# A change to a kernel

A Trainium2 kernel in raw Bass. Each change is traced through the code before it is run; then its result is given, and at the end why.

## The inputs

The reference program's inputs, by name, type and shape:

~~~text
L0_attn_hidden_states: float32 [4, 512, 128]
L0_attn_Wq: float32 [128, 128]
L0_attn_bq: float32 [128]
L0_attn_Wqa: float32 [128, 16]
L0_attn_bqa: float32 [16]
L0_attn_Wk: float32 [128, 128]
L0_attn_bk: float32 [128]
L0_attn_Wka: float32 [128, 16]
L0_attn_bka: float32 [16]
L0_attn_Wt: float32 [128, 128]
L0_attn_bt: float32 [128]
L0_ffn_w_gate: float32 [352, 128]
L0_ffn_w_up: float32 [352, 128]
L0_ffn_w_down: float32 [128, 352]
L0_c: float32 [4, 128]
L0_wmod: float32 [128, 768]
L1_attn_W_in: float32 [2, 512, 128]
L1_attn_conv_w: float32 [2, 256, 4]
L1_attn_conv_b: float32 [2, 256]
L1_attn_W_x: float32 [2, 40, 256]
L1_attn_W_dt: float32 [2, 256, 8]
L1_attn_b_dt: float32 [2, 256]
L1_attn_A_log: float32 [2, 256, 16]
L1_attn_D: float32 [2, 256]
L1_attn_W_out: float32 [2, 128, 256]
L1_ffn_router_w: float32 [8, 128]
L1_ffn_w1: float32 [8, 128, 512]
L1_ffn_b1: float32 [8, 512]
L1_ffn_w2: float32 [8, 512, 128]
L1_ffn_b2: float32 [8, 128]
L1_c: float32 [4, 128]
L1_wmod: float32 [128, 768]
~~~

## The kernel

This version passes the check below. Parts that the changes do not touch are left out, as marked.

~~~python
from contextlib import ExitStack
import numpy as np
import concourse.bass as bass
from concourse import mybir
ALU = mybir.AluOpType
ACT = mybir.ActivationFunctionType
AX = mybir.AxisListType.X
F32 = mybir.dt.float32
BF16 = mybir.dt.bfloat16
U32 = mybir.dt.uint32
P = 128
B, S, D = 4, 512, 128
TB = S // P
NT = B * TB
T = B * S
H = 16
DH = D // H
SCALE = 1.0 / DH ** 0.5
LN_EPS = 1e-5
GATE_MIN = 0.25
FF = 352
QB = 16
QMAX = 6.0
ROUND = 2.0 ** 22
ROUND_LOW = 2.0 ** 22 + 1.0
TIE_DOWN = 1.0 - 2.0 ** -24
L = 2
DI = 2 * D
IC = DI // P
NS = 16
KC = 4
DR = 8
E = 8
HID = 512
HC = HID // P
CAP = max(1, int(S * 2.0 / E) + 1)
V_CT = 0
V_BQ = V_CT + 2 * B
V_BK = V_BQ + 1
V_BQA = V_BK + 1
V_BKA = V_BQA + 1
V_CW = V_BKA + 1
V_CB = V_CW + L * IC * KC
V_BDT = V_CB + L * IC
V_AL = V_BDT + L * IC
V_DV = V_AL + L * IC * NS
NV = V_DV + L * IC
def turns(engine, count):
    yield 0
    with engine.Fori(1, count) as i:
        yield i
def after(engine, semaphore, value):
    if not isinstance(value, int) or value > 0:
        engine.wait_ge(semaphore, value)
class Chain:
    def __init__(self, engine, sem):
        self.engine, self.sem, self.count = engine, sem, 0
    def mark(self, ins):
        ins.then_inc(self.sem, 1)
        self.count += 1
        return self.count
    def need(self, value):
        self.engine.wait_ge(self.sem, value)
    def link(self, ins):
        self.need(self.mark(ins))
def adaln_kernel(nc, x_in, vecs_in, bt_in, b2_in, w_mod_in, w_attn_in, w_ffn_in, w_in_in, w_x_in, w_dt_in,
                 w_out_in, w_router_in, b1_in, w1_in, w2_in, out):
    with ExitStack() as ctx:
        def sb(name, shape, dt=F32):
            return ctx.enter_context(nc.sbuf_tensor(name, shape, dt))
        def sem(name):
            return ctx.enter_context(nc.semaphore(name))
        ps = ctx.enter_context(nc.psum_tensor("ps", [P, 8, 512], F32))
        ident = sb("ident", [P, P])
        ones = sb("ones", [P, P])
        vecs = sb("vecs", [P, NV])
        eps = sb("eps", [P, 1])
        bt_row = sb("bt_row", [1, D])
        w_mod = sb("w_mod", [P, 2, 6 * D])
        w_attn = sb("w_attn", [P, 5, D])
        x_tok = sb("x_tok", [P, NT, D])
        xn = sb("xn", [P, NT, D])
        hT = sb("hT", [P, T])
        silu_c = sb("silu_c", [P, 2 * B])
        mod_cols = sb("mod_cols", [P, 6, B])
# ... lines 86 to 104 left out
        NQW = 6 * D + FF
# ... lines 106 to 121 left out
        KD = [P, P, FF - 2 * P]
        def x_flat(b):
            return x4[:, b % 2, :, :].rearrange("p t d -> p (t d)")
        def hid_flat(pair):
            return hid[:, pair % 2, :, :].rearrange("p t f -> p (t f)")
# ... lines 127 to 135 left out
        SP = S + KC - 1
        XD, DTP = [4, 5], 6
# ... lines 138 to 154 left out
        DT_AT = [4, 8, 12]
        LAG = 3
        SHARE = [3, 6, 9, 12, 15]
        NORMAL = [n for n in range(NS) if n not in SHARE]
        ROWS_AHEAD, INC_AHEAD, OUT_AT, Y_AT, SKIP_AT = 3, 3, 5, 2, 8
        DA_BUF = {n: i % 2 for i, n in enumerate(NORMAL)}
        HS_BUF = [n % 3 for n in range(NS - 1)] + [1]
# ... lines 162 to 164 left out
        YS, DBU, DAP, BB, CB, OUT = 0, 2, 4, 6, 7, 6
        def shares(n):
            return sum(m < n for m in SHARE)
        def normals(n):
            return n - shares(n)
        def rows_before(n):
            return n + sum(m < n + ROWS_AHEAD for m in SHARE)
        ROWS = NS + len(SHARE)
        def since(buf, n):
            return next(d for d in range(1, NS + 1) if buf.get((n - d) % NS) == buf[n])
        HS_SINCE = [since(dict(enumerate(HS_BUF)), n) for n in range(NS)]
        DA_SINCE = {n: since(DA_BUF, n) for n in NORMAL} | {n: since({m: 0 for m in SHARE}, n) for n in SHARE}
        MULT_SINCE = {n: since({m: 0 for m in NORMAL}, n) for n in NORMAL}
        INC_SINCE = {n: since({m: i % 2 for i, m in enumerate(SHARE)}, n) for n in SHARE}
        BE = B * E
        SLOTS = CAP - 1
# ... lines 181 to 190 left out
        top_at = sb("top_at", [BE, 8], U32)
        last_at = sb("last_at", [BE, 1])
        token_no = dbu[0:BE, 1, 0, :]
        chosen = dbu[0:BE, 1, 1, :]
        slot_be = hs_all[0:BE, 0:S]
        slot_rows = hs_all[0:BE, S:S + S // 2].bitcast(BF16)
        gate_rest = hs_all[0:BE, 2 * S:3 * S]
        gate_mid = hs_all[0:BE, 3 * S:3 * S + S // 2].bitcast(BF16)
        gate_parts = bc_parts[:, 0, :]
        end_w = hc_all[0:2 * BE, 0:S]
        end_rhs = q_mag[0:2 * BE, 0:B * D].rearrange("p (b d) -> p b d", b=B)
        own_batch = sb("own_batch", [BE, B])
        slot_tok = w_attn[:, 2, :].rearrange("p (t n) -> p t n", t=TB)
        last_tok = w_attn[:, 3, :].rearrange("p (t n) -> p t n", t=TB)
        slot_no = sb("slot_no", [P, P])
        slot_of = sb("slot_of", [P, 1])
        pick = big[:, 0:2 * TB * P].rearrange("p (k t n) -> p k t n", k=2, t=TB)
        place = big[:, 1024:1024 + 2 * S].rearrange("p (k s) -> p k s", k=2)
        xn_b = big[:, 2048:2048 + TB * D].rearrange("p (t d) -> p t d", t=TB)
        xg = big[:, 2560:2560 + 2 * P].rearrange("p (k n) -> p k n", k=2)
        gelu = big[:, 3072:3072 + HC * P].rearrange("p (c n) -> p c n", c=HC)
        y_slots = big[:, 3584:3584 + 2 * D].rearrange("p (k d) -> p k d", k=2)
        xl = big[:, 4096:4096 + BE].rearrange("p (b e) -> p b e", b=B)
        hl = big[:, 4128:4128 + BE * HC].rearrange("p (f b) -> p f b", b=B)
        yl = big[:, 4256:4256 + BE].rearrange("p (b e) -> p b e", b=B)
        gated_sum = big[:, 4608:4608 + S].rearrange("p (t d) -> p t d", t=TB)
        gate_rows = big[:, 5632:5632 + S]
        mod_b = sb("mod_b", [P, 2])
        ACC, SLOT, GATE, XG, HH, YY, XL, HL = range(8)
        ld_vec, ld_mod, ld_x, ld_attn, ld_bt = sem("ld_vec"), sem("ld_mod"), sem("ld_x"), sem("ld_attn"), sem("ld_bt")
        consts = sem("consts")
# ... lines 222 to 226 left out
        stat_ready, std_ready, xn_ready = sem("stat_ready"), sem("std_ready"), sem("xn_ready")
# ... lines 228 to 238 left out
        ld_mamba = sem("ld_mamba")
        a_exp, a_ready = sem("a_exp"), sem("a_ready")
        LN = ["m_in", "m_u0", "m_z", "m_conv", "m_u", "m_xd", "m_dtl", "m_hi", "m_r1", "m_mid", "m_lo", "m_dtp",
              "m_abs", "m_pos", "m_ln", "m_dt", "m_dtu"]
        sems = [{n: sem(f"{n}_{l}") for n in LN} for l in range(L)]
        c_bb, c_cb, c_bs, c_inc, c_da, c_cs, c_bm, c_scan, c_hc, c_sum, c_y, c_out, c_h = (sem(n) for n in (
            "c_bb", "c_cb", "c_bs", "c_inc", "c_da", "c_cs", "c_bm", "c_scan", "c_hc", "c_sum", "c_y", "c_out", "c_h"))
        pad_ready, decay_zero, diag_ready = sem("pad_ready"), sem("decay_zero"), sem("diag_ready")
        m_back, m_x = sem("m_back"), sem("m_x")
        ld_moe = sem("ld_moe")
        ld_w = sem("ld_w")
        e_rt, e_sh, e_exp, e_s, e_str = (sem(n) for n in ("e_rt", "e_sh", "e_exp", "e_s", "e_str"))
        e_slot, e_slot_tr, e_slot_tok, e_gate, e_hi, e_rest, e_mid, e_lo, e_end = (sem(n) for n in (
            "e_slot", "e_slot_tr", "e_slot_tok", "e_gate", "e_hi", "e_rest", "e_mid", "e_lo", "e_end"))
        last_pe, last_act, l_b1, l_yT, l_end = (sem(n) for n in ("last_pe", "last_act", "l_b1", "l_yT", "l_end"))
        e_gate_rows = sem("e_gate_rows")
        e_batch, e_pick, e_gather, e_xg, e_rows, e_place, e_h, e_g, e_y, e_ye, e_scatter, e_sum, e_drain, e_x = (
            sem(n) for n in ("e_batch", "e_pick", "e_gather", "e_xg", "e_rows", "e_place", "e_h", "e_g", "e_y", "e_ye",
                             "e_scatter", "e_sum", "e_drain", "e_x"))
        dve_chain, pool_chain = sem("dve_chain"), sem("pool_chain")
        stored = sem("stored")
        block = ctx.enter_context(nc.Block())
        def vec(col, n=1):
            return vecs[:, col:col + n]
        @block.sync
        def _(sp):
            sp.dma_start(vecs[:], vecs_in).then_inc(ld_vec, 16)
            sp.dma_start(w_mod[:], w_mod_in).then_inc(ld_mod, 16)
            sp.dma_start(x_tok[:], x_in).then_inc(ld_x, 16)
            sp.dma_start(w_attn[:], w_attn_in).then_inc(ld_attn, 16)
            sp.dma_start(bt_row[:], bt_in).then_inc(ld_bt, 16)
            sp.dma_start(w_ffn[:], w_ffn_in).then_inc(ld_ffn, 16)
            for dst, src in ((w_in, w_in_in), (w_x, w_x_in), (w_dt, w_dt_in), (w_out, w_out_in)):
                sp.dma_start(dst[:], src).then_inc(ld_mamba, 16)
            sp.wait_ge(f_wtr, 1)
            for dst, src in ((w_router[:], w_router_in), (b1[:], b1_in), (end_rhs[0:BE], b2_in)):
                sp.dma_start(dst, src).then_inc(ld_moe, 16)
            sp.wait_ge(c_y, L * B)
            for half in range(2):
                es = slice(half * E // 2, (half + 1) * E // 2)
                sp.dma_start(w1[:, es, :], w1_in[:, es, :]).then_inc(ld_w, 16)
                sp.dma_start(w2[:, es, :, :], w2_in[:, es, :, :]).then_inc(ld_w, 16)
            for b in range(B):
                sp.wait_ge(e_x, b + 1)
                sp.dma_start(out[:, b * TB:(b + 1) * TB, :], x_tok[:, b * TB:(b + 1) * TB, :]).then_inc(stored, 16)
            sp.wait_ge(stored, 16 * B)
        @block.gpsimd
        def _(pool):
            chain = Chain(pool, pool_chain)
            nc.gpsimd.memset(ones[:], 1.0).then_inc(consts, 1)
            nc.gpsimd.memset(eps[:], LN_EPS).then_inc(consts, 1)
            pool.wait_ge(consts, 2)
            nc.gpsimd.affine_select(out=ident[:], in_=ones[:], compare_op=ALU.is_equal, fill=0.0, base=0,
                                    pattern=[[-1, P]], channel_multiplier=1).then_inc(consts, 1)
            nc.gpsimd.iota(slot_no[:], pattern=[[1, P]], base=1, channel_multiplier=0, allow_small_or_imprecise_dtypes=True)
            nc.gpsimd.iota(slot_of[:], pattern=[[0, 1]], base=1, channel_multiplier=1, allow_small_or_imprecise_dtypes=True)
            nc.gpsimd.memset(row_sel[:], 0.0).then_inc(consts, 1)
            for part in range(3):
                pool.wait_ge(consts, 4 + part)
                nc.gpsimd.affine_select(out=row_sel[:], in_=row_sel[:], compare_op=ALU.not_equal, fill=1.0,
                                        base=-2 * NS * part, pattern=[[-1, 2 * NS], [0, P]],
                                        channel_multiplier=1).then_inc(consts, 1)
            def blocks(ap):
                return ap.rearrange("p (n q) -> p n q", q=QB)
            def divide(q, k, buf, slot):
                n = buf.shape[1] // QB
                pool.wait_ge(q["q_scale"], k + 1)
                nc.gpsimd.tensor_tensor(blocks(buf), blocks(buf), q_inv[:, slot, 0:n].unsqueeze(2).to_broadcast([P, n, QB]),
                                        ALU.mult).then_inc(q["q_divided"], 1)
            def rescale(q, k, buf, mag, slot):
                n = buf.shape[1] // QB
                pool.wait_ge(q["q_rounded"], k + 1)
                nc.gpsimd.tensor_tensor(blocks(buf), blocks(mag), q_scale[:, slot, 0:n].unsqueeze(2).to_broadcast([P, n, QB]),
                                        ALU.mult).then_inc(q["q_done"], 1)
            def modulate_x(b):
                pool.wait_ge(f_xn, b + 1)
                chain.link(nc.gpsimd.tensor_tensor(x4[:, b % 2, :, :], x4[:, b % 2, :, :],
                                                   scale_b[:, b, :].unsqueeze(1).to_broadcast([P, TB, D]), ALU.mult))
                nc.gpsimd.tensor_tensor(x4[:, b % 2, :, :], x4[:, b % 2, :, :],
                                        shift_b[:, b, :].unsqueeze(1).to_broadcast([P, TB, D]), ALU.add).then_inc(f_h, 1)
            divide(q_x, 0, w_ffn[:], 0)
            rescale(q_x, 0, w_ffn[:], q_mag[:], 0)
            modulate_x(0)
            divide(q_x, 1, x_flat(0), 0)
            rescale(q_x, 1, x_flat(0), mag_x, 0)
            pool.wait_ge(f_wT, 3)
            for b in range(B):
                for k, n in enumerate(KD):
                    ins = nc.gpsimd.tensor_tensor(wd_gated[0:n, b, k, :], wdT[0:n, k, :], gates[0:n, 1, b, :], ALU.mult)
                ins.then_inc(f_wd, 1)
            modulate_x(1)
            for pair in range(2 * B + 1):
# ... lines 331 to 339 left out
                if pair % 2 and b + 2 < B:
                    modulate_x(b + 2)
            pool.wait_ge(ld_vec, 16)
            for k in range(L * IC):
                ins = nc.gpsimd.tensor_scalar(diag_d[:, k, :], ident[:], vec(V_DV + k), None, ALU.mult)
            ins.then_inc(diag_ready, 1)
            for l in range(L):
                q = sems[l]
                def dt_times_u(b):
                    pool.wait_ge(q["m_dt"], b + 1)
                    nc.gpsimd.tensor_tensor(dtuT[:, b, :, :], dtT[:, b, :, :], uT[:, b, :, :], ALU.mult).then_inc(q["m_dtu"], 1)
                dt_times_u(0)
                def rows_ready(b, n):
                    pool.wait_ge(c_bs, len(SHARE) * (l * B + b) + shares(n) + 1)
                    pool.wait_ge(q["m_dtu"], b + 1)
                    after(pool, c_scan, NS * (l * B + b) + n - INC_SINCE[n] + 1)
                def increments(b, n):
                    k = shares(n) % 2
                    nc.gpsimd.tensor_tensor(dbu[:, k, :, :], dtuT[:, b, :, :],
                                            b_row[:, k, :].unsqueeze(1).to_broadcast([P, IC, S]),
                                            ALU.mult).then_inc(c_inc, 1)
                for b in turns(pool, B):
                    for n in range(NS):
                        at = NS * (l * B + b) + n
                        if n + INC_AHEAD in SHARE:
                            rows_ready(b, n + INC_AHEAD)
                        pool.wait_ge(c_cs, at + 1)
                        after(pool, c_sum, at - 3)
                        pool.wait_ge(c_scan, at + 1)
                        nc.gpsimd.tensor_tensor(hc[:, n % 4, :, :], hs3[HS_BUF[n]].rearrange("p (i s) -> p i s", i=IC),
                                                c_row[:, n % 4, :].unsqueeze(1).to_broadcast([P, IC, S]),
                                                ALU.mult).then_inc(c_hc, 1)
                        if n + INC_AHEAD in SHARE:
                            increments(b, n + INC_AHEAD)
                        if isinstance(b, int) and n in DT_AT:
                            dt_times_u(1 + DT_AT.index(n))
            pool.wait_ge(m_x, B)
            nc.gpsimd.iota(token_no, pattern=[[1, S]], base=0, channel_multiplier=0,
                           allow_small_or_imprecise_dtypes=True).then_inc(consts, 1)
            chain.link(nc.gpsimd.affine_select(out=own_batch[:], in_=ones[0:BE, 0:B], compare_op=ALU.is_ge, fill=0.0,
                                               base=0, pattern=[[-E, B]], channel_multiplier=1))
            nc.gpsimd.affine_select(out=own_batch[:], in_=own_batch[:], compare_op=ALU.is_ge, fill=0.0,
                                    base=E - 1, pattern=[[E, B]], channel_multiplier=-1).then_inc(consts, 1)
        @block.scalar
        def _(act):
            act.wait_ge(ld_vec, 16)
            nc.scalar.activation(silu_c[:], vec(V_CT, 2 * B), ACT.Silu).then_inc(c_ready, 1)
            act.wait_ge(mod_raw, 3)
            nc.scalar.activation(gate_abs, gates[:], ACT.Abs, scale=2.0).then_inc(mod_abs, 1)
            act.wait_ge(stat_ready, NT)
            act.wait_ge(consts, 3)
            nc.scalar.activation(std[:], mv[:, :, 1], ACT.Sqrt, bias=eps[:, 0:1]).then_inc(std_ready, 1)
            def magnitudes(q, k, buf, mag):
                act.wait_ge(q["q_divided"], k + 1)
                nc.scalar.activation(mag, buf, ACT.Abs, scale=ROUND).then_inc(q["q_mag"], 1)
            for b in range(B):
                act.wait_ge(norm_tr, b + 1)
                act.wait_ge(mod_done, 1)
                nc.scalar.activation(hT[:, b * S:(b + 1) * S], ps[:, b, :], ACT.Identity, bias=mod_cols[:, 0, b:b + 1],
                                     scale=mod_cols[:, 1, b:b + 1]).then_inc(hT_ready, 1)
            for b in range(B):
                act.wait_ge(a_mq, b + 1)
                nc.scalar.activation(mqT[:, b * S:(b + 1) * S], ps[:, 4 + b, :], ACT.Identity,
                                     bias=vec(V_BQ)).then_inc(a_mqT, 1)
            magnitudes(q_x, 0, w_ffn[:], q_mag[:])
            for b in range(B):
# ... lines 406 to 415 left out
            nc.scalar.copy(wdT[0:KD[2], 2, :], ps[0:KD[2], 2, 2 * P:3 * P]).then_inc(f_wT, 1)
            act.wait_ge(stat_ready, 2 * NT)
            nc.scalar.activation(std[:], mv[:, :, 1], ACT.Sqrt, bias=eps[:, 0:1]).then_inc(std_ready, 1)
            act.preload_act_table(ACT.Silu)
            def normalise_x(b):
                act.wait_ge(nmr_ready, 1)
                after(act, f_tr, b - 1)
                for j in range(TB):
                    t = b * TB + j
                    ins = nc.scalar.activation(x4[:, b % 2, j, :], x_tok[:, t, :], ACT.Identity, bias=nmr[:, t:t + 1],
                                               scale=rstd[:, t:t + 1])
                ins.then_inc(f_xn, 1)
            def evacuate_x(b):
                act.wait_ge(f_tr, b + 1)
                after(act, f_gu, 2 * (b - 1))
                nc.scalar.copy(xqT[:, b % 2, :], ps[:, 0, :]).then_inc(f_xqT, 1)
            def evacuate_hidden(pair):
                act.wait_ge(f_htr, pair + 1)
                after(act, f_down, pair - 1)
                src = ps[:, 5:7, 0:3 * P].rearrange("p t (k n) -> p t k n", k=3)
                nc.scalar.copy(hqT[:, pair % 2, :, 0:2, :], src[:, :, 0:2, :])
                nc.scalar.copy(hqT[0:KD[2], pair % 2, :, 2, :], src[0:KD[2], :, 2, :]).then_inc(f_hqT, 1)
# ... lines 438 to 465 left out
            for l in range(L):
# ... lines 467 to 470 left out
                for b in range(B + 2):
# ... lines 472 to 492 left out
                    if 0 < b <= B:
                        for i in range(IC):
                            act.wait_ge(q["m_conv"], IC * (b - 1) + i + 1)
                            nc.scalar.activation(uT[:, b - 1, i, :], conv[:, (b - 1) % 2, i, :], ACT.Silu,
                                                 bias=vec(V_CB + l * IC + i)).then_inc(q["m_u"], 1)
                    if b < B:
                        act.wait_ge(q["m_in"], 2 * b + 2)
                        nc.scalar.activation(zT[:, b, :, :], ps[:, 2:4, :], ACT.Silu).then_inc(q["m_z"], 1)
                    if b >= 2:
                        act.wait_ge(q["m_pos"], b - 1)
                        for i in range(IC):
                            ins = nc.scalar.activation(splus[:, b - 2, i, :], ps[:, DTP + i, :], ACT.Abs,
                                                       bias=vec(V_BDT + l * IC + i))
                        ins.then_inc(q["m_abs"], 1)
                act.preload_act_table_set("natural_log_exp_and_others")
                if l == 0:
                    nc.scalar.activation(a_neg[:].rearrange("p l i n -> p (l i n)"), vec(V_AL, L * IC * NS),
                                         ACT.Exp).then_inc(a_exp, 1)
                def softplus_log(b):
                    act.wait_ge(q["m_abs"], b + 1)
                    nc.scalar.activation(splus[:, b, :, :], splus[:, b, :, :], ACT.Exp, scale=-1.0).then_inc(q["m_ln"], 1)
                    act.wait_ge(q["m_ln"], 2 * b + 1)
                    nc.scalar.activation(splus[:, b, :, :], splus[:, b, :, :], ACT.Ln, bias=1.0).then_inc(q["m_ln"], 1)
                softplus_log(0)
                act.wait_ge(decay_zero, l + 2)
                act.wait_ge(a_ready, 1)
                def store_h(b):
                    act.wait_ge(c_out, l * B + b)
                    cols = slice((b - 1) * S, b * S) if isinstance(b, int) else bass.ds((b - 1) * S, S)
                    nc.scalar.copy(h1T[:, cols], ps[:, OUT, :]).then_inc(c_h, 1)
                for b in turns(act, B):
                    for n in range(NS):
# ... lines 525 to 531 left out
                        for i in range(IC):
                            decay = ps[:, DAP + i, 1:S] if n in SHARE else da[:, DA_BUF[n], i, 1:S]
                            ins = nc.scalar.activation(decay, dtT[:, b, i, 1:S], ACT.Exp, scale=a_neg[:, l, i, n:n + 1])
                        ins.then_inc(c_da, 1)
                        if n + ROWS_AHEAD in SHARE:
                            m = n + ROWS_AHEAD
# ... lines 538 to 544 left out
                store_h(B)
            act.wait_ge(stat_ready, 4 * NT)
            nc.scalar.activation(std[:], mv[:, :, 1], ACT.Sqrt, bias=eps[:, 0:1]).then_inc(std_ready, 1)
            for b in range(B):
                act.wait_ge(norm_tr, 2 * B + b + 1)
                nc.scalar.activation(hT[:, b * S:(b + 1) * S], ps[:, b, :], ACT.Identity, bias=mod_cols[:, 4, b:b + 1],
                                     scale=mod_cols[:, 5, b:b + 1]).then_inc(hT_ready, 1)
            act.wait_ge(e_sh, 1)
            nc.scalar.activation(s_tok, s_tok, ACT.Exp).then_inc(e_exp, 1)
            act.preload_act_table(ACT.Gelu)
            act.wait_ge(e_slot, 1)
            nc.scalar.copy(slot_rows, slot_be).then_inc(e_hi, 1)
            act.wait_ge(e_gate, 1)
            nc.scalar.copy(gate_parts[0:BE, :], end_w[0:BE, :]).then_inc(e_hi, 1)
            act.wait_ge(e_rest, 1)
            nc.scalar.copy(gate_mid, gate_rest).then_inc(e_mid, 1)
            nc.scalar.copy(gate_parts[BE:2 * BE, :], gate_rest).then_inc(e_mid, 1)
            act.wait_ge(last_pe, 1)
            for b in range(B):
                ins = nc.scalar.activation(xl[:, b, :], ps[:, XL, b * E:(b + 1) * E], ACT.Identity,
                                           bias=mod_cols[:, 4, b:b + 1], scale=mod_cols[:, 5, b:b + 1])
            ins.then_inc(last_act, 1)
            def expert_gelu(at, e):
                act.wait_ge(e_h, at + 1)
                after(act, e_y, at)
                for c in range(HC):
                    ins = nc.scalar.activation(gelu[:, c, :], ps[:, HH, c * P:(c + 1) * P], ACT.Gelu,
                                               bias=b1[:, e * HC + c:e * HC + c + 1])
                ins.then_inc(e_g, 1)
            def slot_outputs(at, e):
                act.wait_ge(e_y, at + 1)
                after(act, e_scatter, at - 1)
                nc.scalar.copy(y_slots[:, e % 2, :], ps[:, YY, 0:D]).then_inc(e_ye, 1)
            for b in turns(act, B):
                for e in range(E):
                    at = E * b + e
                    first = isinstance(b, int)
                    if e or not first:
                        expert_gelu(at - 1, (e - 1) % E)
                    act.wait_ge(e_gather, at + 1)
                    act.wait_ge(e_batch, b + 1)
                    after(act, e_h, at - 1)
                    nc.scalar.activation(xg[:, e % 2, :], ps[:, XG, 0:P], ACT.Identity, bias=mod_b[:, 0:1],
                                         scale=mod_b[:, 1:2]).then_inc(e_xg, 1)
                    if e or not first:
                        slot_outputs(at - 1, (e - 1) % E)
                    act.wait_ge(e_rows, at + 1)
                    after(act, e_place, at)
                    nc.scalar.copy(gate_rows, ps[:, GATE, :]).then_inc(e_gate_rows, 1)
                    if first and e == 3:
                        act.wait_ge(l_b1, 1)
                        nc.scalar.activation(hl, hl, ACT.Gelu).then_inc(last_act, 1)
            expert_gelu(B * E - 1, E - 1)
            slot_outputs(B * E - 1, E - 1)
        @block.tensor
        def _(pe):
            def modulation():
# ... lines 602 to 616 left out
            def project(bank, sem_, lhsT, rhs):
                nc.tensor.matmul(ps[:, bank, :], lhsT, rhs, start=True, stop=True).then_inc(sem_, 1)
            modulation()
            pe.wait_ge(consts, 3)
            for b in range(B):
                pe.wait_ge(xn_ready, TB * (b + 1))
                pe.wait_ge(mod_done, 1)
                for j in range(TB):
# ... lines 625 to 657 left out
            def transpose_x(b):
                pe.wait_ge(q_x["q_done"], b + 2)
                after(pe, f_xqT, b)
                pe.wait_ge(f_wT, 3)
                for j in range(TB):
                    mm = nc.tensor.transpose(ps[:, 0, j * P:(j + 1) * P], x4[:, b % 2, j, :], ident[:])
                mm.then_inc(f_tr, 1)
            def gate_and_up(pair):
                b, h = divmod(pair, 2)
                pe.wait_ge(f_xqT, b + 1)
                after(pe, f_silu, pair)
                after(pe, f_hid, pair)
                for i in range(2):
                    for j in range(2):
                        mm = nc.tensor.matmul(ps[:, 1 + 2 * i + j, 0:FF], xqT[:, b % 2, (2 * h + j) * P:(2 * h + j + 1) * P],
                                              wgT[:, i, :], start=True, stop=True)
                mm.then_inc(f_gu, 1)
            def transpose_hidden(pair):
                pe.wait_ge(q_h["q_done"], pair + 1)
                after(pe, f_hqT, pair)
                for j in range(2):
                    for k, n in enumerate(KD):
                        mm = nc.tensor.transpose(ps[0:n, 5 + j, k * P:(k + 1) * P], hid[:, pair % 2, j, k * P:k * P + n],
                                                 ident[:])
                mm.then_inc(f_htr, 1)
            def down(pair):
                pe.wait_ge(f_hqT, pair + 1)
                pe.wait_ge(f_wd, B)
                after(pe, f_x, pair)
                for j in range(2):
                    for k, n in enumerate(KD):
                        mm = nc.tensor.matmul(ps[:, 7, j * P:(j + 1) * P], hqT[0:n, pair % 2, j, k, :],
                                              wd_gated[0:n, pair // 2, k, :], start=(k == 0), stop=(k == 2))
                mm.then_inc(f_down, 1)
# ... lines 692 to 717 left out
                def project_in(b, half):
                    if l:
                        pe.wait_ge(c_h, b + 1)
                    after(pe, q[["m_u0", "m_z"][half]], [2, 1][half] * b)
                    for i in range(IC):
                        mm = nc.tensor.matmul(ps[:, 2 * half + i, :], w_in[:, l, (2 * half + i) * P:(2 * half + i + 1) * P],
                                              src[:, b * S:(b + 1) * S], start=True, stop=True)
                    mm.then_inc(q["m_in"], 1)
# ... lines 726 to 748 left out
                def add_skip(b):
                    for i in range(IC):
                        nc.tensor.matmul(ps[:, YS + i, :], diag_d[:, l * IC + i, :], uT[:, b, i, :], start=False, stop=False)
                def add_state(at, n):
                    pe.wait_ge(c_hc, at + 1)
                    for i in range(IC):
                        mm = nc.tensor.matmul(ps[:, YS + i, :], ident[:], hc[:, n % 4, i, :], start=(n == 0),
                                              stop=(n == NS - 1))
                    mm.then_inc(c_sum, 1)
                def project_out(b):
                    for i in range(IC):
                        mm = nc.tensor.matmul(ps[:, OUT, :], w_out[:, l, i, :], y_sb[:, i, :], start=(i == 0),
                                              stop=(i == IC - 1 and l == 0))
                    if l:
                        cols = slice(b * S, (b + 1) * S) if isinstance(b, int) else bass.ds(b * S, S)
                        mm = nc.tensor.matmul(ps[:, OUT, :], ident[:], hT[:, cols], start=False, stop=True)
                    mm.then_inc(c_out, 1)
# ... lines 766 to 807 left out
            for b in range(B):
                pe.wait_ge(xn_ready, 2 * NT + TB * (b + 1))
                pe.wait_ge(m_x, B)
                for j in range(TB):
# ... lines 812 to 815 left out
            for t in range(NT):
                mm = nc.tensor.matmul(ps[:, 4, t * E:(t + 1) * E], hT[:, t * P:(t + 1) * P], w_router[:], start=True, stop=True)
            mm.then_inc(e_rt, 1)
            pe.wait_ge(e_s, 1)
            for c in range(TB):
                mm = nc.tensor.transpose(ps[0:BE, 5, c * P:(c + 1) * P],
                                         s_perm[:, c, :, :].rearrange("p b e -> p (b e)"), ident[:])
            mm.then_inc(e_str, 1)
            pe.wait_ge(e_slot, 1)
            for c in range(TB):
                mm = nc.tensor.transpose(ps[:, YY, c * BE:(c + 1) * BE], slot_be[:, c * P:(c + 1) * P], ident[0:BE, 0:BE])
            mm.then_inc(e_slot_tr, 1)
            pe.wait_ge(e_slot_tok, 2)
            for b in range(B):
                for c in range(TB):
                    mm = nc.tensor.matmul(ps[:, XL, b * E:(b + 1) * E], xn[:, b * TB + c, :],
                                          last_tok[:, c, b * E:(b + 1) * E], start=(c == 0), stop=(c == TB - 1))
            mm.then_inc(last_pe, 1)
            def gather(b, at, e):
                pe.wait_ge(e_pick, at + 1)
                pe.wait_ge(e_batch, b + 1)
                after(pe, e_xg, at)
                for c in range(TB):
                    mm = nc.tensor.matmul(ps[:, XG, 0:P], xn_b[:, c, :], pick[:, e % 2, c, :], start=(c == 0),
                                          stop=(c == TB - 1))
                mm.then_inc(e_gather, 1)
            def rows(at, e):
                after(pe, e_place, at)
                nc.tensor.matmul(ps[:, SLOT, :], row_sel[0:BE, bass.ds(at, 1), :].rearrange("p r n -> p (r n)"), slot_rows,
                                 start=True, stop=True)
                nc.tensor.matmul(ps[:, GATE, :], row_sel[:, bass.ds(at, 1), :].rearrange("p r n -> p (r n)"), gate_parts,
                                 start=True, stop=True).then_inc(e_rows, 1)
            def hidden(at, e):
                pe.wait_ge(e_xg, at + 1)
                after(pe, e_g, at)
                for c in range(HC):
                    mm = nc.tensor.matmul(ps[:, HH, c * P:(c + 1) * P], w1[:, e, c * P:(c + 1) * P], xg[:, e % 2, :],
                                          start=True, stop=True)
                mm.then_inc(e_h, 1)
            def outputs(at, e):
                pe.wait_ge(e_g, at + 1)
                after(pe, e_ye, at)
                for c in range(HC):
                    mm = nc.tensor.matmul(ps[:, YY, 0:D], gelu[:, c, :], w2[:, e, c, :], start=(c == 0), stop=(c == HC - 1))
                mm.then_inc(e_y, 1)
            def scatter(b, at, e):
                pe.wait_ge(e_ye, at + 1)
                pe.wait_ge(e_place, at + 1)
                if e == 0:
                    after(pe, e_drain, b)
                for j in range(TB):
                    mm = nc.tensor.matmul(ps[:, ACC, j * P:(j + 1) * P], place[:, e % 2, j * P:(j + 1) * P],
                                          y_slots[:, e % 2, :], start=(e == 0 and j == 0), stop=False)
                mm.then_inc(e_scatter, 1)
                if e == E - 1:
                    pe.wait_ge(e_end, 1)
                    pe.wait_ge(l_end, 1)
                    for j in range(TB):
                        mm = nc.tensor.matmul(ps[:, ACC, j * P:(j + 1) * P], end_w[:, j * P:(j + 1) * P],
                                              end_rhs[:, b, :], start=False, stop=(j == TB - 1))
                    mm.then_inc(e_sum, 1)
            def last_hidden(experts):
                pe.wait_ge(last_act, 1)
                for e in experts:
                    for c in range(HC):
                        mm = nc.tensor.matmul(ps[:, HL, (e * HC + c) * B:(e * HC + c + 1) * B], w1[:, e, c * P:(c + 1) * P],
                                              xl[:, :, e], start=True, stop=True)
                mm.then_inc(last_pe, 1)
            def last_outputs(experts):
                pe.wait_ge(last_act, 2)
                for e in experts:
                    for c in range(HC):
                        mm = nc.tensor.matmul(ps[:, XL, e * B:(e + 1) * B], w2[:, e, c, :], hl[:, e * HC + c, :],
                                              start=(c == 0), stop=(c == HC - 1))
                mm.then_inc(last_pe, 1)
            pe.wait_ge(ld_w, 16 * 4)
            for b in turns(pe, B):
                for e in range(E):
                    at = E * b + e
                    first = isinstance(b, int)
                    if first and e == 0:
                        gather(b, at, e)
                        pe.wait_ge(e_hi, 2)
                        pe.wait_ge(e_lo, 1)
                        rows(at, e)
                        continue
                    hidden(at - 1, (e - 1) % E)
                    if e >= 2:
                        scatter(b, at - 2, e - 2)
                    elif not first:
                        scatter(b - 1, at - 2, E + e - 2)
                    gather(b, at, e)
                    if first and e == 1:
                        last_hidden(range(E // 2))
                    outputs(at - 1, (e - 1) % E)
                    rows(at, e)
                    if first and e == 2:
                        last_hidden(range(E // 2, E))
                    if first and e == 4:
                        last_outputs(range(E // 2))
                    if first and e == 5:
                        last_outputs(range(E // 2, E))
                    if first and e == 7:
                        pe.wait_ge(l_yT, 1)
                        nc.tensor.transpose(ps[0:BE, HL, 0:P], yl.rearrange("p b e -> p (b e)"),
                                            ident[:]).then_inc(last_pe, 1)
            hidden(B * E - 1, E - 1)
            scatter(B - 1, B * E - 2, E - 2)
            outputs(B * E - 1, E - 1)
            scatter(B - 1, B * E - 1, E - 1)
        @block.vector
        def _(dve):
            v = nc.vector
            chain = Chain(dve, dve_chain)
            def layer_norm_stats():
                for t in range(NT):
                    m = chain.mark(v.bn_stats(stats[:, t, :], x_tok[:, t, :]))
                for t in range(NT):
                    chain.need(m - NT + 1 + t)
                    v.bn_aggr(mv[:, t, :], stats[:, t, :]).then_inc(stat_ready, 1)
            def normalise(turn):
                dve.wait_ge(std_ready, turn)
                chain.link(v.reciprocal(rstd[:], std[:]))
                for t in range(NT):
                    v.tensor_scalar(xn[:, t, :], x_tok[:, t, :], mv[:, t, 0:1], rstd[:, t:t + 1], ALU.subtract,
                                    ALU.mult).then_inc(xn_ready, 1)
            def scales(q, buf, slot):
                n = buf.shape[1] // QB
                chain.link(v.tensor_reduce(q_amax[:, 0:n], buf.rearrange("p (n q) -> p n q", q=QB), AX, ALU.max,
                                           apply_absolute_value=True))
                chain.link(v.tensor_scalar(q_scale[:, slot, 0:n], q_amax[:, 0:n], 1.0 / QMAX, 1e-12, ALU.mult, ALU.max))
                chain.link(v.reciprocal(q_inv[:, slot, 0:n], q_scale[:, slot, 0:n]))
                v.tensor_scalar(q_inv[:, slot, 0:n], q_inv[:, slot, 0:n], TIE_DOWN, None, ALU.mult).then_inc(q["q_scale"], 1)
            def round_fp4(q, k, buf, mag):
                dve.wait_ge(q["q_divided"], k + 1)
                dve.wait_ge(q["q_mag"], k + 1)
                chain.link(v.scalar_tensor_tensor(buf, mag, ROUND_LOW, buf, ALU.max, ALU.add))
                v.scalar_tensor_tensor(mag, mag, ROUND_LOW, buf, ALU.max, ALU.subtract).then_inc(q["q_rounded"], 1)
# ... lines 954 to 1020 left out
            def scales_x(b):
                dve.wait_ge(f_h, b + 1)
                dve.wait_ge(q_x["q_done"], b + 1)
                scales(q_x, x_flat(b), 0)
            def add_down(pair):
                dve.wait_ge(f_down, pair + 1)
                xh = x_tok[:, 2 * pair:2 * pair + 2, :]
                v.tensor_tensor(xh, xh, ps[:, 7, 0:2 * P].rearrange("p (t d) -> p t d", t=2), ALU.add).then_inc(f_x, 1)
# ... lines 1029 to 1054 left out
            for l in range(L):
# ... lines 1056 to 1093 left out
                def softplus(b):
                    dve.wait_ge(q["m_ln"], 2 * b + 2)
                    dve.wait_ge(q["m_pos"], b + 1)
                    v.tensor_tensor(dtT[:, b, :, :], dtT[:, b, :, :], splus[:, b, :, :], ALU.add).then_inc(q["m_dt"], 1)
                softplus(0)
                v.memset(ps[:, DAP:DAP + IC, 0:1], 0.0).then_inc(decay_zero, 1)
                def gate_y(b):
                    dve.wait_ge(c_sum, NS * (l * B + b))
                    v.tensor_tensor(y_sb[:], ps[:, YS:YS + IC, :], zT[:, b - 1, :, :], ALU.mult).then_inc(c_y, 1)
                for b in turns(dve, B):
                    for n in range(NS):
# ... lines 1105 to 1121 left out
                        else:
                            dve.wait_ge(c_inc, len(SHARE) * (l * B + b) + shares(n) + 1)
                            decay = ps[:, DAP:DAP + IC, :].rearrange("p i s -> p (i s)")
                            step = dbu[:, shares(n) % 2, :, :].rearrange("p i s -> p (i s)")
                        v.tensor_tensor_scan(hs3[HS_BUF[n]], decay, step, 0.0, ALU.mult, ALU.add).then_inc(c_scan, 1)
                        if isinstance(b, int) and n + 1 in DT_AT:
                            softplus(1 + DT_AT.index(n + 1))
                gate_y(B)
            for b in range(B):
# ... lines 1131 to 1135 left out
                xb = x_tok[:, b * TB:(b + 1) * TB, :].rearrange("p t d -> p (t d)")
                v.tensor_tensor(xb, xb, gated, ALU.add).then_inc(m_x, 1)
            dve.wait_ge(m_x, B)
            layer_norm_stats()
# ... lines 1140 to 1148 left out
            for b in range(B):
                ins = v.tensor_tensor(s_perm[:, :, b, :], s_tok[:, b * TB:(b + 1) * TB, :],
                                      s_red[:, 1, b * TB:(b + 1) * TB].unsqueeze(2).to_broadcast([P, TB, E]), ALU.mult)
            ins.then_inc(e_s, 1)
            dve.wait_ge(e_str, 1)
            v.tensor_copy(s_be, ps[0:BE, 5, :])
            chain.link(v.tensor_copy(s_left, ps[0:BE, 5, :]))
            for _ in range(CAP // 8):
                chain.link(v.max(top8[:], s_left))
                chain.link(v.match_replace(out=s_left, in_to_replace=top8[:], in_values=s_left, imm_value=-1.0))
            chain.link(v.max(top8[:], s_left))
            chain.link(v.max_index(top_at[:], top8[:], s_left))
            chain.link(v.tensor_copy(last_at[:], top_at[:, 0:1]))
            dve.wait_ge(consts, 8)
            chain.link(v.tensor_scalar(chosen, token_no, last_at[:], None, ALU.is_equal))
            chain.link(v.scalar_tensor_tensor(chosen, s_left, -1.0, chosen, ALU.is_equal, ALU.add))
            chain.link(v.tensor_tensor_scan(slot_be, ones[0:BE, 0:1].to_broadcast([BE, S]), chosen, 0.0, ALU.mult, ALU.add))
            v.tensor_tensor(slot_be, slot_be, chosen, ALU.mult).then_inc(e_slot, 1)
            v.tensor_tensor(end_w[0:BE, :], chosen, s_be, ALU.mult).then_inc(e_gate, 1)
            dve.wait_ge(e_slot_tr, 1)
            v.tensor_copy(slot_tok.rearrange("p c n -> p (c n)"), ps[:, YY, 0:TB * BE]).then_inc(e_slot_tok, 1)
            dve.wait_ge(e_slot_tok, 1)
            v.tensor_scalar(last_tok, slot_tok, float(CAP), None, ALU.is_equal).then_inc(e_slot_tok, 1)
            dve.wait_ge(e_hi, 2)
            dve.wait_ge(e_gate, 1)
            v.tensor_tensor(gate_rest, end_w[0:BE, :], gate_parts[0:BE, :], ALU.subtract).then_inc(e_rest, 1)
            def load_batch(b):
                after(dve, e_gather, E * b)
                after(dve, e_xg, E * b)
                v.tensor_copy(xn_b, xn[:, bass.ds(b * TB, TB), :])
                v.tensor_copy(mod_b[:], mod_cols[:, 4:6, bass.ds(b, 1)].rearrange("p i b -> p (i b)")).then_inc(e_batch, 1)
            def add_batch(b):
                dve.wait_ge(e_sum, b)
                v.tensor_tensor(gated_sum, ps[:, ACC, :].rearrange("p (t d) -> p t d", t=TB),
                                gates[:, 3, bass.ds(b - 1, 1), :].to_broadcast([P, TB, D]), ALU.mult).then_inc(e_drain, 1)
                dve.wait_ge(e_drain, b)
                xb = x_tok[:, bass.ds((b - 1) * TB, TB), :]
                v.tensor_tensor(xb, xb, gated_sum, ALU.add).then_inc(e_x, 1)
            def one_hot_rows(at, e):
                dve.wait_ge(e_rows, at + 1)
                dve.wait_ge(e_gate_rows, at + 1)
                after(dve, e_scatter, at - 1)
                v.scalar_tensor_tensor(place[:, e % 2, :], ps[:, SLOT, :], slot_of[:, 0:1], gate_rows, ALU.is_equal,
                                       ALU.mult).then_inc(e_place, 1)
            load_batch(0)
            dve.wait_ge(e_mid, 2)
            v.tensor_tensor(gate_parts[2 * BE:3 * BE, :], gate_rest, gate_mid, ALU.subtract).then_inc(e_lo, 1)
            v.scalar_tensor_tensor(end_w[BE:2 * BE, :], slot_be, float(CAP), end_w[0:BE, :], ALU.is_equal,
                                   ALU.mult).then_inc(e_end, 1)
            for b in turns(dve, B):
                for e in range(E):
# ... lines 1200 to 1203 left out
                    v.tensor_tensor(pick[:, e % 2, :, :], slot_tok[:, :, bass.ds(at, 1)].to_broadcast([P, TB, P]),
                                    slot_no[:].unsqueeze(1).to_broadcast([P, TB, P]), ALU.is_equal).then_inc(e_pick, 1)
                    if e or not isinstance(b, int):
                        one_hot_rows(at - 1, (e - 1) % E)
                    if e == 2 and not isinstance(b, int):
                        add_batch(b)
                    if e == 3 and isinstance(b, int):
                        dve.wait_ge(last_pe, 3)
                        v.tensor_tensor(hl, ps[:, HL, 0:BE * HC].rearrange("p (f b) -> p f b", b=B),
                                        b1[:].unsqueeze(2).to_broadcast([P, E * HC, B]), ALU.add).then_inc(l_b1, 1)
                    if e == 6 and isinstance(b, int):
                        dve.wait_ge(last_pe, 5)
                        v.tensor_copy(yl, ps[:, XL, 0:BE].rearrange("p (e b) -> p b e", e=E)).then_inc(l_yT, 1)
                    if e == 7 and isinstance(b, int):
                        dve.wait_ge(last_pe, 6)
                        dve.wait_ge(consts, 9)
                        v.tensor_tensor(end_rhs[BE:2 * BE, :, :], ps[0:BE, HL, 0:P].unsqueeze(1).to_broadcast([BE, B, D]),
                                        own_batch[:].unsqueeze(2).to_broadcast([BE, B, D]), ALU.mult).then_inc(l_end, 1)
# ... lines 1222 to 1254 left out
        "b1_in": f("L1_ffn_b1").reshape(E * HC, P).T,
        "w1_in": f("L1_ffn_w1").transpose(1, 0, 2),
        "w2_in": f("L1_ffn_w2").reshape(E, HC, P, D).transpose(2, 0, 1, 3),
    }
def kernel(**inputs):
    import concourse.bacc as bacc
    from concourse.bass_utils import run_bass_kernel_spmd
    nc = bacc.Bacc("TRN2", target_bir_lowering=False, num_devices=1)
    arrays = {n: np.ascontiguousarray(a) for n, a in _layout(inputs).items()}
    args = {n: nc.dram_tensor(n, a.shape, mybir.dt.from_np(a.dtype), kind="ExternalInput").ap()
            for n, a in arrays.items()}
    out = nc.dram_tensor("out", (P, NT, D), F32, kind="ExternalOutput").ap()
    adaln_kernel(nc, *args.values(), out)
    r = run_bass_kernel_spmd(nc, [arrays], core_ids=[0])
    return r.results[0]["out"].transpose(1, 0, 2).reshape(B, S, D)
~~~

## The check

Each version is built for the chip and then run in the instruction-level simulator with its race detector on. The run must end, and the outputs must be finite and agree with the reference within bounds. A version can fail by a data race, a semaphore race, a deadlock, NaN or inf, wrong values, a read of memory that it has not written, or a refusal by the build. The simulator fills memory that was never written with NaN and refuses most reads of bytes that still belong to an earlier tile.

## Change 1, to the kernel above

~~~diff
--- before.py
+++ after.py
@@ -64,7 +64,7 @@
     def link(self, ins):
         self.need(self.mark(ins))
 def adaln_kernel(nc, x_in, vecs_in, bt_in, b2_in, w_mod_in, w_attn_in, w_ffn_in, w_in_in, w_x_in, w_dt_in,
-                 w_out_in, w_router_in, b1_in, w1_in, w2_in, out):
+                 w_out_in, w_router_in, b1_in, w1_in, w2_in, xn_rows, out):
     with ExitStack() as ctx:
         def sb(name, shape, dt=F32):
             return ctx.enter_context(nc.sbuf_tensor(name, shape, dt))
@@ -200,8 +200,10 @@
         end_w = hc_all[0:2 * BE, 0:S]
         end_rhs = q_mag[0:2 * BE, 0:B * D].rearrange("p (b d) -> p b d", b=B)
         own_batch = sb("own_batch", [BE, B])
+        first_row = sb("first_row", [BE, 1])
+        last_row = sb("last_row", [BE, 1], U32)
+        xl_rows = w_attn[0:BE, 3, :]
         slot_tok = w_attn[:, 2, :].rearrange("p (t n) -> p t n", t=TB)
-        last_tok = w_attn[:, 3, :].rearrange("p (t n) -> p t n", t=TB)
         slot_no = sb("slot_no", [P, P])
         slot_of = sb("slot_of", [P, 1])
         pick = big[:, 0:2 * TB * P].rearrange("p (k t n) -> p k t n", k=2, t=TB)
@@ -248,10 +250,11 @@
         ld_moe = sem("ld_moe")
         ld_w = sem("ld_w")
         e_rt, e_sh, e_exp, e_s, e_str = (sem(n) for n in ("e_rt", "e_sh", "e_exp", "e_s", "e_str"))
-        e_slot, e_slot_tr, e_slot_tok, e_gate, e_hi, e_rest, e_mid, e_lo, e_end = (sem(n) for n in (
-            "e_slot", "e_slot_tr", "e_slot_tok", "e_gate", "e_hi", "e_rest", "e_mid", "e_lo", "e_end"))
+        e_slot, e_slot_tr, e_gate, e_hi, e_rest, e_mid, e_lo, e_end = (sem(n) for n in (
+            "e_slot", "e_slot_tr", "e_gate", "e_hi", "e_rest", "e_mid", "e_lo", "e_end"))
         last_pe, last_act, l_b1, l_yT, l_end = (sem(n) for n in ("last_pe", "last_act", "l_b1", "l_yT", "l_end"))
         e_gate_rows = sem("e_gate_rows")
+        st_rows, ld_last, e_last = sem("st_rows"), sem("ld_last"), sem("e_last")
         e_batch, e_pick, e_gather, e_xg, e_rows, e_place, e_h, e_g, e_y, e_ye, e_scatter, e_sum, e_drain, e_x = (
             sem(n) for n in ("e_batch", "e_pick", "e_gather", "e_xg", "e_rows", "e_place", "e_h", "e_g", "e_y", "e_ye",
                              "e_scatter", "e_sum", "e_drain", "e_x"))
@@ -278,6 +281,8 @@
                 es = slice(half * E // 2, (half + 1) * E // 2)
                 sp.dma_start(w1[:, es, :], w1_in[:, es, :]).then_inc(ld_w, 16)
                 sp.dma_start(w2[:, es, :, :], w2_in[:, es, :, :]).then_inc(ld_w, 16)
+            sp.wait_ge(xn_ready, 3 * NT)
+            sp.dma_start(xn_rows.rearrange("(t p) d -> p t d", p=P), xn[:]).then_inc(st_rows, 16)
             for b in range(B):
                 sp.wait_ge(e_x, b + 1)
                 sp.dma_start(out[:, b * TB:(b + 1) * TB, :], x_tok[:, b * TB:(b + 1) * TB, :]).then_inc(stored, 16)
@@ -380,6 +385,16 @@
                                                base=0, pattern=[[-E, B]], channel_multiplier=1))
             nc.gpsimd.affine_select(out=own_batch[:], in_=own_batch[:], compare_op=ALU.is_ge, fill=0.0,
                                     base=E - 1, pattern=[[E, B]], channel_multiplier=-1).then_inc(consts, 1)
+            chain.link(nc.gpsimd.memset(first_row[:], float(S * (B - 1))))
+            for b in range(B - 1, 0, -1):
+                chain.link(nc.gpsimd.affine_select(out=first_row[:], in_=first_row[:], compare_op=ALU.is_ge,
+                                                   fill=float(S * (b - 1)), base=-E * b, pattern=[[0, 1]],
+                                                   channel_multiplier=1))
+            nc.gpsimd.memset(xl_rows, 0.0).then_inc(consts, 1)
+            pool.wait_ge(e_last, 1)
+            pool.wait_ge(st_rows, 16)
+            pool.wait_ge(consts, 10)
+            nc.gpsimd.indirect_dma_start(xl_rows, None, xn_rows, bass.IndirectOffsetOnAxis(last_row[:], 0)).then_inc(ld_last, 16)
         @block.scalar
         def _(act):
             act.wait_ge(ld_vec, 16)
@@ -825,12 +840,9 @@
             for c in range(TB):
                 mm = nc.tensor.transpose(ps[:, YY, c * BE:(c + 1) * BE], slot_be[:, c * P:(c + 1) * P], ident[0:BE, 0:BE])
             mm.then_inc(e_slot_tr, 1)
-            pe.wait_ge(e_slot_tok, 2)
-            for b in range(B):
-                for c in range(TB):
-                    mm = nc.tensor.matmul(ps[:, XL, b * E:(b + 1) * E], xn[:, b * TB + c, :],
-                                          last_tok[:, c, b * E:(b + 1) * E], start=(c == 0), stop=(c == TB - 1))
-            mm.then_inc(last_pe, 1)
+            def last_tokens():
+                pe.wait_ge(ld_last, 16)
+                nc.tensor.transpose(ps[:, XL, 0:BE], xl_rows, ident[0:BE, 0:BE]).then_inc(last_pe, 1)
             def gather(b, at, e):
                 pe.wait_ge(e_pick, at + 1)
                 pe.wait_ge(e_batch, b + 1)
@@ -906,9 +918,11 @@
                         scatter(b - 1, at - 2, E + e - 2)
                     gather(b, at, e)
                     if first and e == 1:
-                        last_hidden(range(E // 2))
+                        last_tokens()
                     outputs(at - 1, (e - 1) % E)
                     rows(at, e)
+                    if first and e == 1:
+                        last_hidden(range(E // 2))
                     if first and e == 2:
                         last_hidden(range(E // 2, E))
                     if first and e == 4:
@@ -1159,16 +1173,15 @@
             chain.link(v.max(top8[:], s_left))
             chain.link(v.max_index(top_at[:], top8[:], s_left))
             chain.link(v.tensor_copy(last_at[:], top_at[:, 0:1]))
-            dve.wait_ge(consts, 8)
+            dve.wait_ge(consts, 10)
+            v.tensor_tensor(last_row[:], last_at[:], first_row[:], ALU.add).then_inc(e_last, 1)
             chain.link(v.tensor_scalar(chosen, token_no, last_at[:], None, ALU.is_equal))
             chain.link(v.scalar_tensor_tensor(chosen, s_left, -1.0, chosen, ALU.is_equal, ALU.add))
             chain.link(v.tensor_tensor_scan(slot_be, ones[0:BE, 0:1].to_broadcast([BE, S]), chosen, 0.0, ALU.mult, ALU.add))
             v.tensor_tensor(slot_be, slot_be, chosen, ALU.mult).then_inc(e_slot, 1)
             v.tensor_tensor(end_w[0:BE, :], chosen, s_be, ALU.mult).then_inc(e_gate, 1)
             dve.wait_ge(e_slot_tr, 1)
-            v.tensor_copy(slot_tok.rearrange("p c n -> p (c n)"), ps[:, YY, 0:TB * BE]).then_inc(e_slot_tok, 1)
-            dve.wait_ge(e_slot_tok, 1)
-            v.tensor_scalar(last_tok, slot_tok, float(CAP), None, ALU.is_equal).then_inc(e_slot_tok, 1)
+            chain.link(v.tensor_copy(slot_tok.rearrange("p c n -> p (c n)"), ps[:, YY, 0:TB * BE]))
             dve.wait_ge(e_hi, 2)
             dve.wait_ge(e_gate, 1)
             v.tensor_tensor(gate_rest, end_w[0:BE, :], gate_parts[0:BE, :], ALU.subtract).then_inc(e_rest, 1)
@@ -1264,6 +1277,7 @@
     args = {n: nc.dram_tensor(n, a.shape, mybir.dt.from_np(a.dtype), kind="ExternalInput").ap()
             for n, a in arrays.items()}
     out = nc.dram_tensor("out", (P, NT, D), F32, kind="ExternalOutput").ap()
-    adaln_kernel(nc, *args.values(), out)
+    xn_rows = nc.dram_tensor("xn_rows", (T, D), F32, kind="Internal").ap()
+    adaln_kernel(nc, *args.values(), xn_rows, out)
     r = run_bass_kernel_spmd(nc, [arrays], core_ids=[0])
     return r.results[0]["out"].transpose(1, 0, 2).reshape(B, S, D)
~~~

### Trace

1. The diff, hunk by hunk.
- Signature and `kernel`: a DRAM tensor `xn_rows` [2048, 128] fp32.
- Buffers: `first_row` [32,1] fp32, `last_row` [32,1] U32, `xl_rows = w_attn[0:BE, 3, :]`; `last_tok` removed.
- Semaphores: `e_slot_tok` removed; `st_rows`, `ld_last`, `e_last` added.
- SP: stores `xn` to `xn_rows` after `xn_ready >= 48`.
- Pool: fills `first_row`, zeroes `xl_rows` (a new `consts` increment), gathers rows into `xl_rows`.
- TensorE: the XL matmuls become `last_tokens()`, a transpose into bank XL = 6, called at b = 0, e = 1; `last_hidden(range(4))` moves behind `rows(1, 1)`.
- VectorE: `consts` wait 8 becomes 10, `last_row` is computed, the `slot_tok` copy is chained.
- ScalarE is unchanged.

2. The `consts` count. Increments: `ones` 1, `eps` 2, `ident` 3, `row_sel` memset 4, three selects 5 to 7, `token_no` 8, second `own_batch` select 9, the `xl_rows` memset 10. This matches the old waits 8 and 9. Ten needs every increment. `first_row` is linked through `chain` before the memset issues, so `dve.wait_ge(consts, 10)` covers it. The later `dve.wait_ge(consts, 9)` sits behind the wait for 10 on the same engine and is already met.

3. Values of `first_row`. The memset gives 1536. For b = 3 partitions with p − 24 < 0 take 1024; for b = 2, p < 16 take 512; for b = 1, p < 8 take 0. Row p = 8b + e holds 512b. `last_at` is at most 511, so `last_row` is at most 2047, inside 2048 rows and exact in fp32. The pattern `(t p) d` puts tile t, partition p at row 128t + p, so batch b starts at 512b. Indices agree.

4. The store and the gather. `xn_ready` reaches 48 after the third `normalise`, consistent with `pe.wait_ge(xn_ready, 2 * NT + TB * (b + 1))` ending at 48. The gather waits on `e_last` (indices), `st_rows >= 16` (the DRAM rows) and `consts >= 10` (the memset). The Trainium skill, "DMA: Bandwidth & Descriptors", places indirect DMAs on GpSimd and asks for a completion wait between dependent DMAs; both hold. `last_at` is linked before the add reads it. Earlier readers of `w_attn[:, 3, :]` are in lines left out; the memset follows `pool.wait_ge(m_x, B)`.

5. The transpose. Input [32, 128], identity [32, 32], output `ps[:, XL, 0:32]` of [128, 32] fp32, column 8b + e, as `xl` reads it. It waits `ld_last >= 16`. Shapes and memories are legal for TensorE. Bank 6 was `OUT` in the scan; `c_h` readers precede `m_x` through left-out lines.

6. The removed block. It carried `pe.wait_ge(e_slot_tok, 2)`, which put TensorE behind the VectorE read of bank YY. Does `outputs(0, 0)` still write YY after that copy? `gather(0, 0, 0)` waits `e_pick >= 1`, and the first `pick` instruction issues after `chain.link` on the copy. That closes the bank, and also the `slot_tok` read. The block also raised `last_pe` to 1 before TensorE entered its loop; that increment has moved.

7. Who waits on `last_pe >= 1`? ScalarE, before its expert loop: `act.wait_ge(last_pe, 1)` follows the `gate_mid` copies and precedes `for b in turns(act, B)`. The Trainium skill, "PSUM — Partial Sum Buffer", states that the ScalarE queue is strict FIFO, so nothing in the loop runs until the wait is met. Inside that loop are the only increments of `e_xg`, `e_gate_rows`, `e_g` and `e_ye`.

8. Who raises `last_pe`? All increments are TensorE's: `last_tokens` 1, two `last_hidden` 2 and 3, two `last_outputs` 4 and 5, the final transpose 6. The numbering matches the VectorE waits 3, 5 and 6. The first one now lies inside the loop.

9. TensorE, first trips, b = 0.
- e = 0: `gather(0, 0, 0)` needs `e_pick >= 1` and `e_batch >= 1`; `after(pe, e_xg, 0)` emits nothing. `e_gather` becomes 1. `e_hi >= 2` and `e_lo >= 1` come from code ahead of the ScalarE wait and from VectorE. `rows(0, 0)` raises `e_rows` to 1, then `continue`.
- e = 1: the first call is `hidden(0, 0)`, which opens with `pe.wait_ge(e_xg, at + 1)`, that is `e_xg >= 1`. `gather(0, 1, 1)` would also need `after(pe, e_xg, 1)`. Only behind both comes `last_tokens()`.

10. Is there a cycle? `e_xg` reaches 1 only by the activation into `xg[:, 0, :]` at ScalarE's b = 0, e = 0. That activation is behind `act.wait_ge(last_pe, 1)`. `last_pe` reaches 1 only by the transpose in `last_tokens()`, which is behind `pe.wait_ge(e_xg, 1)` in TensorE's program order. Each engine waits for the other. Could left-out lines break it? The ScalarE stretch from `e_sh` to the end and the TensorE stretch from `e_rt` to the end are printed whole, and neither holds an increment of these two semaphores beyond those named in steps 8 and 10. The cycle does not depend on timing.

11. The other engines at that point. VectorE writes `pick` for e = 0 and 1 (its waits there are left out), then `one_hot_rows(0, 0)` waits `e_gate_rows >= 1`, which ScalarE never gives. Pool finishes its gather, and `ld_last` reaches 16 with no waiter reached. SP waits `e_x >= 1`. No middle or last trip is ever run.

12. Before the stall. Does the move of the `consts` wait or the SP store block earlier? Pool's tail needs `m_x >= 4`, raised by VectorE before its `consts` wait; the store needs `xn_ready >= 48`, also earlier on VectorE. Pool's `consts >= 10` precedes nothing VectorE needs first, and `e_last` is raised right after. No earlier cycle. The `last_row` add has two SBUF inputs, both starting at partition 0, with a 4-byte SBUF output; on an fp32 add written as uint32 the Trainium skill does not say, so a refusal there or at the indirect DMA stays a small open risk.

13. Weighing. Steps 2 to 6 close the new accesses to `first_row`, `last_row`, `xn_rows`, `xl_rows` and bank YY. Step 10 gives a wait cycle between TensorE (`e_xg >= 1`) and ScalarE (`last_pe >= 1`) that is certain on every schedule. A build refusal would come earlier but has no line supporting it. The forecast is a deadlock at b = 0, e = 1 of the expert loop.

Verdict before the run: it deadlocks (chance of passing: 2 in 100).

### Result

The version deadlocked.

~~~text
DeadlockException: Deadlock detected!
simulate(): machine quiescent with 27 timeline(s) still parked — deadlock:
  core 0 I-1788: parked on SemWait { wait: SyncWait { sync_type: semaphore, id: 222, ant_name: Some("last_pe"), wait_mode: sem_ge_imm, wait_value: Some(1), wait_reg: None }, receive_overhead_ns: 8 }
  core 0 I-3325: parked on SemWait { wait: SyncWait { sync_type: semaphore, id: 234, ant_name: Some("e_xg"), wait_mode: sem_ge_imm, wait_value: Some(1), wait_reg: None }, receive_overhead_ns: 29 }
  core 0 I-5432: parked on SemWait { wait: SyncWait { sync_type: semaphore, id: 227, ant_name: Some("e_gate_rows"), wait_mode: sem_ge_imm, wait_value: Some(1), wait_reg: None }, receive_overhead_ns: 7 }
[cut]
~~~

## Trying a fix

Step 10 found this fault. I-1788, parked on `last_pe` at 1, is ScalarE before its expert loop; I-3325, parked on `e_xg` at 1, is TensorE in `hidden(0, 0)`; I-5432, on `e_gate_rows`, is the VectorE wait of step 11. The `xl` evacuation must follow ScalarE's first `xg` writes.

~~~diff
--- before.py
+++ after.py
@@ -575,9 +575,4 @@
             nc.scalar.copy(gate_mid, gate_rest).then_inc(e_mid, 1)
             nc.scalar.copy(gate_parts[BE:2 * BE, :], gate_rest).then_inc(e_mid, 1)
-            act.wait_ge(last_pe, 1)
-            for b in range(B):
-                ins = nc.scalar.activation(xl[:, b, :], ps[:, XL, b * E:(b + 1) * E], ACT.Identity,
-                                           bias=mod_cols[:, 4, b:b + 1], scale=mod_cols[:, 5, b:b + 1])
-            ins.then_inc(last_act, 1)
             def expert_gelu(at, e):
                 act.wait_ge(e_h, at + 1)
@@ -607,4 +602,10 @@
                     after(act, e_place, at)
                     nc.scalar.copy(gate_rows, ps[:, GATE, :]).then_inc(e_gate_rows, 1)
+                    if first and e == 1:
+                        act.wait_ge(last_pe, 1)
+                        for lb in range(B):
+                            ins = nc.scalar.activation(xl[:, lb, :], ps[:, XL, lb * E:(lb + 1) * E], ACT.Identity,
+                                                       bias=mod_cols[:, 4, lb:lb + 1], scale=mod_cols[:, 5, lb:lb + 1])
+                        ins.then_inc(last_act, 1)
                     if first and e == 3:
                         act.wait_ge(l_b1, 1)
~~~

ScalarE now waits for `last_pe` only after serving `e_g`, `e_xg`, `e_ye` and `e_gate_rows` for trip 1, so TensorE can pass `last_tokens()` and `rows(1, 1)` and reach `last_hidden`, where `last_act` 1 arrives. The counts keep their order, and `lb` leaves the outer `b` intact. What remains is the untested gather: its uint32 indices, its call form, and orderings through left-out lines. That risk is modest against a certain cure of the cycle. Chance of passing: 82 in 100.

The patched version passed the check.

The run confirms that the wait cycle is gone and that the gathered last rows give values within the bounds; the patched version was not run on a chip. The patch cures the fault: it moves a wait and its reads and adds no new wait. No part of the change is given up. The plural in "ScalarE's first `xg` writes", above the patch, asks for more than is needed: TensorE reaches `last_tokens()` with `e_xg` at 1, the first write alone.

## Why change 1 failed

The rule comes from the code: each engine meets its waits in program order, so a wait cannot be met by an increment that stands behind a wait for the first engine's later work. In the original kernel the ScalarE wait was safe, because the XL matmuls gave their increment before TensorE entered its expert loop.

A chip would hang as well (not run): the Trainium skill, "Debugging Trainium Hangs", lists unsatisfiable semaphore waits as a cause of hangs.

The trace in hindsight. Step 10 decided it, and step 11 foresaw the VectorE wait. Step 7 is false in one detail: `e_g` and `e_ye` are also raised after the loop, by `expert_gelu(B * E - 1, E - 1)` and `slot_outputs(B * E - 1, E - 1)`. Both calls stand behind the same wait, so the forecast is not affected.

Steps 4 and 5 rested on left-out lines for the earlier users of `w_attn[:, 3, :]` and bank 6, and step 11 on the left-out waits before `pick`. The build accepted the uint32 `last_row` add and the indirect DMA, which settles the doubt of step 12. The patched version keeps both and passed, so the simulator also accepts their values. The trace named no second fault, and the run of the patched version showed none.

To carry over. When a change moves a semaphore increment to a later place in an engine's program, list every wait on that value and check whether the waiting engine still has to produce something, directly or through another engine, that the moved increment now stands behind. Where the new place is inside a loop, as here, run the first two trips of both engines side by side.
